# A change to a kernel

A Trainium2 kernel in raw Bass. Each change is traced through the code before it is run; then its result is given, and at the end why.

## The inputs

From the reference program:

~~~python
kernel_name = 'mk_seq_postln_d2_jaxref_r8_f1b0a7'
~~~

The reference program's inputs, by name, type and shape:

~~~text
L0_attn_x: float32 [8, 512, 128]
L0_attn_ln_w: float32 [128]
L0_attn_ln_b: float32 [128]
L0_attn_Wq: float32 [128, 64]
L0_attn_Wk: float32 [128, 64]
L0_attn_Wv: float32 [128, 128]
L0_attn_gk_w1: float32 [128, 16]
L0_attn_gk_w2: float32 [16, 64]
L0_attn_gk_b2: float32 [64]
L0_attn_Wg: float32 [128, 128]
L0_attn_rms_w: float32 [8]
L0_attn_Wo: float32 [128, 128]
L0_attn_W1: float32 [128, 256]
L0_attn_b1: float32 [256]
L0_attn_W2: float32 [256, 128]
L0_attn_b2: float32 [128]
L0_ffn_router_w: float32 [8, 128]
L0_ffn_experts_bias: float32 [8]
L0_ffn_w1: float32 [8, 128, 256]
L0_ffn_w3: float32 [8, 128, 256]
L0_ffn_w2: float32 [8, 256, 128]
L0_ffn_sw1: float32 [1, 128, 256]
L0_ffn_sw3: float32 [1, 128, 256]
L0_ffn_sw2: float32 [1, 256, 128]
L1_attn_w_qkv: float32 [384, 128]
L1_attn_w_fc: float32 [128, 128]
L1_attn_b_fc: float32 [128]
L1_attn_gamma: float32 [128]
L1_attn_beta: float32 [128]
L1_ffn_w1: float32 [128, 512]
L1_ffn_b1: float32 [512]
L1_ffn_w2: float32 [512, 128]
L1_ffn_b2: float32 [128]
~~~

## The kernel

This version passes the check below. Parts that the changes do not touch are left out, as marked.

~~~python
from contextlib import ExitStack
import concourse.bass as bass
from concourse import mybir
F32 = mybir.dt.float32
F32R = mybir.dt.float32r
I32 = mybir.dt.int32
U32 = mybir.dt.uint32
ALU = mybir.AluOpType
ACT = mybir.ActivationFunctionType
AX = mybir.AxisListType
P = 128
HEAD = 4
EPS = 1e-5
GATE_NORM = 16.0
def at(n):
    return HEAD + (max(n, 0) if isinstance(n, int) else n)
def build(nc, a, out):
    B, T, D = a["L0_attn_x"].shape
    assert D == P and B % 2 == 0
    TILES = T // P
# ... lines 21 to 24 left out
    E, _, HID = a["L0_ffn_w1"].shape
    HALVES = HID // P
    UNITS = (E + 1) * HALVES
# ... lines 28 to 31 left out
    with ExitStack() as ctx:
        def sb(name, shape, dt=F32):
            return ctx.enter_context(nc.sbuf_tensor(name, shape, dt))
        starts = {"pe": [], "act": [], "dve": [], "pool": []}
        def sem(name, engine=None):
            s = ctx.enter_context(nc.semaphore(name))
            if engine:
                starts[engine].append(s)
            return s
        apart = ctx.enter_context(nc.semaphore("apart"))
        def wait_apart(eng, s, value):
            eng.wait_ge(s, value)
            eng.sem_inc(apart, 1)
# ... lines 45 to 57 left out
        def there(b):
            return not isinstance(b, int) or 0 <= b < B
        bank = [ctx.enter_context(nc.psum_tensor(f"bank{i}", [P, 512], F32)) for i in range(8)]
        ident = sb("ident", [P, P])
        ones = sb("ones", [P, P])
        head_mean = sb("head_mean", [P, P])
        eps_row = sb("eps_row", [P, TILES])
        minus_half = sb("minus_half", [P, TILES])
# ... lines 66 to 72 stand in the diff
        gk_b = sb("gk_b", [HK, 1])
        b1_col = sb("b1_col", [P, MLP0])
        b2_col = sb("b2_col", [P, 1])
        ebias = sb("ebias", [P, E])
        f_b1 = sb("f_b1", [P, MLP1])
        f_b2 = sb("f_b2", [P, 1])
        bfc = sb("bfc", [P, P])
        gamma = sb("gamma", [P, P])
# ... lines 81 to 91 left out
        r_raw = sb("r_raw", [E, P])
        r_hi = sb("r_hi", [P, E], F32R)
        r_lo = sb("r_lo", [P, E], F32R)
# ... lines 95 to 100 left out
        R = sb("R", [P, B, TILES, P])
        gate = sb("gate", [P, B, T])
        rms_o = R[:, :, :, :].rearrange("p b j d -> p b (j d)")
        work = sb("work", [P, 24, T])
        workr = sb("workr", [P, 16, T], F32R)
        def buf(i):
            return work[:, i, :]
        def tok(i):
            return work[:, i, :].rearrange("p (j d) -> p j d", d=P)
        def bufr(i):
            return workr[:, i, :]
        wq_raw, wk_raw, wo_raw = buf(8)[:, 0:HK], buf(8)[:, HK:2 * HK], buf(9)[:, 0:P]
        gkw1, gkw1_t, gkw2 = buf(10)[:, 0:LOWR], work[0:LOWR, 11, 0:P], work[0:LOWR, 11, P:P + HK]
        w_raw = work[:, 12:16, :].rearrange("p n t -> p (n t)")[:, 0:NB0 * P].rearrange("p (n c) -> p n c", c=P)
        w_fold = work[:, 16:20, :].rearrange("p n t -> p (n t)")[:, 0:NB0 * P].rearrange("p (n c) -> p n c", c=P)
        EXPERTS = (E + 1) * HID
        UP1, DN1 = 3 * EXPERTS, 3 * EXPERTS + MLP1 * P
# ... lines 118 to 135 left out
        prep_dve = sem("prep_dve", "dve")
# ... lines 137 to 187 left out
        def flat(t):
            return t[:, :, :].rearrange("p a b -> p (a b)")
        def project(pe, o, start_col, x_hi, x_lo, start=True, stop=True):
            hi, lo = late(start_col)
            return mm3(pe, o, hi, lo, x_hi, x_lo, start=start, stop=stop)
        def mm3(pe, o, weight_hi, weight_lo, x_hi, x_lo, start=True, stop=True):
            pe.matmul(o, weight_hi, x_hi, start=start, stop=False)
            pe.matmul(o, weight_hi, x_lo, start=False, stop=False)
            return pe.matmul(o, weight_lo, x_hi, start=False, stop=stop)
        def turn_tiles(pe, o, x):
            for j in range(TILES):
                m = pe.transpose(o[:, j * P:(j + 1) * P], x(j), ident[:, :])
            return m
        class Norm:
            def __init__(self, name):
# ... lines 203 to 208 left out
                self.ready = sem(f"{name}_ready", "dve")
        def norm_moments(dve, n, b, x):
            for j in range(TILES):
                dve.bn_stats(n.stats[:, j, :], x[:, j, :]).then_inc(n.moments_ready, 1)
            wait_apart(dve, n.moments_ready, at((TILES + 1) * b + TILES))
            for j in range(TILES):
                i = dve.bn_aggr(n.moments[:, j, :], n.stats[:, j, :])
            i.then_inc(n.moments_ready, 1)
        def norm_rstd(pool, n, b):
            pool.wait_ge(n.moments_ready, at((TILES + 1) * (b + 1)))
            pool.tensor_tensor(n.var_eps[:, :], n.moments[:, :, 1], eps_row[:, :], ALU.add).then_inc(n.rstd_ready, 1)
            pool.wait_ge(n.rstd_ready, at(2 * b + 1))
            pool.tensor_tensor(n.rstd[:, :], n.var_eps[:, :], minus_half[:, :], ALU.pow).then_inc(n.rstd_ready, 1)
        def norm_apply(dve, n, b, o, x):
            dve.wait_ge(n.rstd_ready, at(2 * b + 2))
            for j in range(TILES):
                i = dve.tensor_scalar(o[:, j, :], x[:, j, :], n.moments[:, j, 0:1], n.rstd[:, j:j + 1],
                                      ALU.subtract, ALU.mult)
            i.then_inc(n.ready, 1)
# ... lines 228 to 277 left out
        def gla_loads(sp, load):
            with sp.Fori(1, B // 2) as i:
                b = 2 * i
                for r in range(2):
                    sp.wait_ge(g_norm.ready, at(b + r - 1))
                    load(b + r, r)
        def gla_pe(pe):
            def step(s, r):
# ... lines 286 to 302 left out
                if there(s):
                    pe.wait_ge(g_norm.ready, at(s + 1))
                    pe.wait_ge(g_ln_ready, at(s - 1))
                    turn_tiles(pe, bank[0], lambda j: g_xhat[r][:, j, :]).then_inc(g_turned, 1)
# ... lines 307 to 366 left out
        def gla_dve(dve):
            def step(s, r):
# ... lines 369 to 372 left out
                if there(b):
                    dve.wait_ge(g_v_ready, at(b + 1))
                    for k in range(DK):
                        dve.wait_ge(g_k_done, at(DK * b + k + 1))
                        dve.scalar_tensor_tensor(out=g_kv[k][:, :], in0=bank[4 + k][:, :], scalar=w_bias[:, K0 + k:K0 + k + 1],
                                                 in1=g_v[:, :], op0=ALU.add, op1=ALU.mult).then_inc(g_kv_ready, 1)
# ... lines 379 to 381 left out
                if there(b):
# ... lines 383 to 385 left out
                    dve.scalar_tensor_tensor(out=g_ls[:, :], in0=g_z[:, :], scalar=0.0, in1=g_log[:, :],
                                             op0=ALU.min, op1=ALU.subtract).then_inc(g_ls_ready, 1)
# ... lines 388 to 395 left out
                if there(b):
                    for k in range(DK):
# ... lines 398 to 404 left out
                        dve.scalar_tensor_tensor(out=g_S[k][:, :], in0=bank[Q_BANK[k]][:, :],
                                                 scalar=w_bias[:, Q0 + k:Q0 + k + 1], in1=g_S[k][:, :],
                                                 op0=ALU.add, op1=ALU.mult).then_inc(g_qS_ready, 1)
            pipelined(dve, step, 2)
        def gla_pool(pool):
            def step(s, r):
# ... lines 411 to 418 left out
                if there(s - 2):
                    pool.wait_ge(g_r_ready, at(s - 1))
                    pool.tensor_tensor(rms_o[:, s - 2, :], g_o[r][:, :], g_r[:, :], ALU.mult).then_inc(g_rms_ready, 1)
                if there(b):
# ... lines 423 to 428 left out
                    pool.tensor_tensor(g_o[1 - r][:, :], g_S[0][:, :], g_S[2][:, :], ALU.add).then_inc(g_o_ready, 1)
                if there(s):
                    for half, raw in enumerate((gate[:, s, :], rms_o[:, s, :])):
                        pool.wait_ge(late_hi, at(2 * s + half + 1))
                        pool.tensor_tensor(w_late_lo[:, half * B + s, :], raw, w_late_hi[:, half * B + s, :].bitcast(F32),
                                           ALU.subtract).then_inc(late_lo, 1)
# ... lines 435 to 467 left out
        h_out = Norm("h_out")
        def mid_sync(sp):
            def load(b, r):
                sp.dma_start(h_x[r][:, :, :], a["L0_attn_x"][b].rearrange("(j p) d -> p j d", p=P)).then_inc(h_loaded[r], 16)
            for r in range(2):
                sp.wait_ge(g_norm.ready, at(B - 1 + r))
# ... lines 474 to 479 left out
        def mid_pe(pe):
            def step(s, r):
# ... lines 482 to 489 left out
                if there(b):
                    pe.wait_ge(h_norm.ready, at(b + 1))
                    pe.wait_ge(h_lo_ready, at(b))
                    turn_tiles(pe, bank[2], lambda j: h_xhat[:, j, :]).then_inc(h_turned, 1)
# ... lines 494 to 502 left out
                if there(b):
                    pe.wait_ge(h_y_ready, at(b + 1))
                    pe.wait_ge(h_x1_ready, at(b))
                    turn_tiles(pe, bank[1], lambda j: h_y[:, j * P:(j + 1) * P]).then_inc(h_y_turned, 1)
# ... lines 507 to 514 left out
                if there(b):
                    pe.wait_ge(h_y2_ready, at(b + 1))
                    pe.wait_ge(h_acc_ready, at(b))
                    turn_tiles(pe, bank[6], lambda j: h_y2[:, j * P:(j + 1) * P]).then_inc(h_y2_turned, 1)
            pipelined(pe, step, 3)
        def mid_act(act):
            def step(s, r):
# ... lines 522 to 525 left out
                if there(b):
                    act.wait_ge(h_wo_done, at(b + 1))
                    act.wait_ge(h_y_turned, at(b))
                    act.activation(h_y[:, :], bank[0][:, :], ACT.Copy).then_inc(h_y_ready, 1)
                b = s - 2
                if there(b):
                    act.wait_ge(h_turned, at(b + 1))
                    act.wait_ge(h_up_done, at(MLP0 * b))
                    act.activation(h_hi[:, :], bank[2][:, :], ACT.Copy).then_inc(h_hi_ready, 1)
# ... lines 535 to 539 left out
                if there(s):
                    act.wait_ge(h_og_ready, at(s + 1))
                    act.wait_ge(h_wo_done, at(s - 1))
                    act.activation(h_oghi[r][:, :], h_og[:, :], ACT.Copy).then_inc(h_oghi_ready, 1)
# ... lines 544 to 551 left out
        def mid_dve(dve):
            def step(s, r):
                b = s - 1
                if there(b):
# ... lines 556 to 558 left out
                    dve.tensor_tensor(flat(h_x1), bank[1][:, :], flat(h_x[1 - r]), ALU.add).then_inc(h_x1_ready, 1)
# ... lines 560 to 562 left out
                if there(b):
                    dve.wait_ge(h_hi_ready, at(b + 1))
                    dve.wait_ge(h_up_done, at(MLP0 * b))
                    dve.tensor_tensor(h_lo[:, :], bank[2][:, :], h_hi[:, :].bitcast(F32), ALU.subtract).then_inc(h_lo_ready, 1)
                if there(s):
                    dve.wait_ge(h_tanh_ready, at(s + 1))
                    dve.scalar_tensor_tensor(out=h_gs[:, :], in0=h_tanh[:, :], scalar=1.0, in1=gate[:, s, :],
                                             op0=ALU.add, op1=ALU.mult).then_inc(h_gs_ready, 1)
# ... lines 571 to 573 left out
                    dve.tensor_tensor(h_og[:, :], h_gs[:, :], rms_o[:, s, :], ALU.mult).then_inc(h_og_ready, 1)
                b = s - 1
                if there(b):
                    dve.wait_ge(h_turned, at(b))
                    norm_apply(dve, h_norm, b, h_xhat, h_x1)
                b = s - 3
                if there(b):
                    dve.wait_ge(h_y2_turned, at(b + 1))
                    dve.wait_ge(h_xx_ready, at(b + 1))
                    dve.wait_ge(h_out.ready, at(b))
                    dve.tensor_tensor(flat(h_acc), bank[6][:, :], R[:, b, :, :].rearrange("p a b -> p (a b)"),
                                      ALU.add).then_inc(h_acc_ready, 1)
                    dve.wait_ge(h_acc_ready, at(b + 1))
                    norm_moments(dve, h_out, b, h_acc)
# ... lines 588 to 594 left out
                if there(b):
                    norm_apply(dve, h_out, b, R[:, b, :, :], h_acc)
            pipelined(dve, step, 3)
        def mid_pool(pool):
            def step(s, r):
                b = s - 1
                if there(b):
                    norm_rstd(pool, h_norm, b)
                    pool.wait_ge(h_x1_ready, at(b + 1))
                    pool.tensor_tensor(R[:, b, :, :].rearrange("p a b -> p (a b)"), flat(h_x[1 - r]), flat(h_x1), ALU.add)\
                        .then_inc(h_xx_ready, 1)
                if there(s):
                    pool.wait_ge(h_oghi_ready, at(s + 1))
                    pool.wait_ge(h_wo_done, at(s - 1))
                    pool.tensor_tensor(h_oglo[r][:, :], h_og[:, :], h_oghi[r][:, :].bitcast(F32), ALU.subtract)\
                        .then_inc(h_oglo_ready, 1)
                b = s - 3
                if there(b):
                    norm_rstd(pool, h_out, b)
                b = s - 2
                if there(b):
                    for c in range(MLP0):
                        pool.wait_ge(h_uphi_ready, at(MLP0 * b + c + 1))
                        pool.wait_ge(h_down_done, at(b - 1))
                        pool.tensor_tensor(h_uplo[c][r][:, :], h_up[c][:, :], h_uphi[c][r][:, :].bitcast(F32), ALU.subtract)\
                            .then_inc(h_uplo_ready, 1)
            pipelined(pool, step, 3)
        DOWN_LAG = 3
        RING = 4
        assert (2 * UNITS) % RING == 0
        m_x = [tok(0), tok(1)]
        m_hi, m_lo = [bufr(0), bufr(1)], [bufr(2), bufr(3)]
        m_logit = sb("m_logit", [P, TILES, E])
        m_top = sb("m_top", [P, TILES, 8])
        m_top_i = sb("m_top_i", [P, TILES, 8], U32)
        m_top_f = sb("m_top_f", [P, TILES, 2])
        m_diff = sb("m_diff", [P, TILES])
        m_th = sb("m_th", [P, TILES])
# ... lines 633 to 642 stand in the diff
        m_loaded = [sem(f"m_loaded{i}") for i in range(2)]
        m_turned = sem("m_turned", "pe")
        m_hi_ready = sem("m_hi_ready", "act")
        m_lo_ready = sem("m_lo_ready", "dve")
        m_logit_done = sem("m_logit_done", "pe")
        m_logit_ready = sem("m_logit_ready", "dve")
        m_chain = sem("m_chain", "dve")
# ... lines 650 to 655 stand in the diff
        m_silu_ready = sem("m_silu_ready", "act")
        m_sc_ready = sem("m_sc_ready", "dve")
        m_prod_ready = sem("m_prod_ready", "dve")
        m_phi_ready = sem("m_phi_ready", "act")
        m_plo_ready = sem("m_plo_ready", "pool")
        m_down_done = sem("m_down_done", "pe")
        m_y_ready = sem("m_y_ready", "act")
        m_y_turned = sem("m_y_turned", "pe")
        m_acc_ready = sem("m_acc_ready", "dve")
        m_out = Norm("m_out")
        ROUTED = E * HALVES
        CHAIN = 8
        def moe_sync(sp):
            for r in range(2):
                sp.wait_ge(h_out.ready, at(r + 1))
                sp.wait_ge(h_xx_ready, at(B - 1 + r))
                sp.dma_start(m_x[r][:, :, :], R[:, r, :, :]).then_inc(m_loaded[r], 16)
# ... lines 673 to 680 stand in the diff
        def moe_pe(pe):
            pe.wait_ge(h_out.ready, at(B))
# ... lines 683 to 702 stand in the diff
                slots, before = units(s, r), units(s - 1, 1 - r)
                for u in range(UNITS):
                    if there(b):
                        if u == 0:
                            pe.wait_ge(m_lo_ready, at(b + 1))
                        up(b, u, q)
                        if u >= HALVES and u % HALVES == 0:
                            if u == HALVES:
                                pe.wait_ge(m_cwlo_ready, at(b + 1))
                            weight(b, u // HALVES - 1, q)
# ... lines 713 to 765 stand in the diff
                if there(b):
                    phi(b, UNITS - 1, slots[UNITS - 1])
            pipelined(act, step, 2)
# ... lines 769 to 837 stand in the diff
                b = s - 1
# ... lines 839 to 847 stand in the diff
            pipelined(pool, step, 2)
        c_x = [tok(0), tok(1)]
        c_hi, c_lo = [bufr(0), bufr(1)], [bufr(2), bufr(3)]
        c_qhi, c_qlo = [bufr(4), bufr(5)], [bufr(6), bufr(7)]
        c_xsum = buf(13)[:, 0:P]
        c_z = [buf(14 + i)[:, 0:P] for i in range(2)]
        c_xb = tok(2)
        c_max, c_bias, c_den, c_rden, c_att = [sb(f"c_{n}", [P, TILES]) for n in ("max", "bias", "den", "rden", "att")]
        c_exp = [buf(3 + j) for j in range(TILES)]
# ... lines 857 to 882 left out
        def att_sync(sp):
            for r in range(2):
                sp.wait_ge(m_out.ready, at(B - 1 + r))
                sp.dma_start(c_x[r][:, :, :], R[:, r, :, :]).then_inc(c_loaded[r], 16)
            with sp.Fori(1, B // 2) as i:
                b = 2 * i
                for r in range(2):
                    sp.wait_ge(c_xbeta_ready, at(b + r - 1))
                    sp.wait_ge(c_xsum_done, at(b + r - 1))
                    sp.dma_start(c_x[r][:, :, :], R[:, b + r, :, :]).then_inc(c_loaded[r], 16)
        def att_pe(pe):
            pe.wait_ge(m_out.ready, at(B))
            def step(s, r):
                if there(s):
                    pe.wait_ge(c_loaded[r], 8 * (s - r) + 16)
                    pe.wait_ge(c_lo_ready, at(s))
                    turn_tiles(pe, bank[0], lambda j: c_x[r][:, j, :]).then_inc(c_turned, 1)
# ... lines 900 to 904 left out
                for j in range(TILES):
# ... lines 906 to 912 left out
                    if j == 1 and there(s):
                        pe.wait_ge(c_lo_ready, at(s + 1))
                        pe.wait_ge(c_qlo_ready, at(s))
                        mm3(pe, bank[1][:, :], qk_hi[:, :], qk_lo[:, :], c_hi[r][:, :], c_lo[r][:, :]).then_inc(c_q_done, 1)
# ... lines 917 to 920 left out
        def att_act(act):
            def step(s, r):
                if there(s):
                    act.wait_ge(c_turned, at(s + 1))
                    act.wait_ge(c_score_done, at(TILES * (s - 1)))
                    act.activation(c_hi[r][:, :], bank[0][:, :], ACT.Copy).then_inc(c_hi_ready, 1)
                    act.wait_ge(c_xsum_done, at(s + 1))
                    act.wait_ge(c_z_done, at(s))
                    act.activation(c_xsum[:, :], bank[2][:, 0:P], ACT.Copy).then_inc(c_xsum_ready, 1)
                b = s - 1
                for j in range(TILES):
                    if there(b):
                        act.wait_ge(c_bias_ready, at(TILES * b + j + 1))
                        act.wait_ge(c_att_ready, at(b))
                        act.activation(c_exp[j][:, :], bank[4 + j][:, :], ACT.Exp, bias=c_bias[:, j:j + 1], scale=SCALE,
                                       accum_out=c_den[:, j:j + 1]).then_inc(c_exp_ready, 1)
                    if j == 1 and there(s):
                        act.wait_ge(c_q_done, at(s + 1))
                        act.activation(c_qhi[r][:, :], bank[1][:, :], ACT.Copy).then_inc(c_qhi_ready, 1)
                        act.wait_ge(c_z_done, at(s + 1))
                        act.wait_ge(c_h_ready, at(s - 1))
                        act.activation(c_z[r][:, :], bank[3][:, 0:P], ACT.Copy).then_inc(c_z_ready, 1)
            pipelined(act, step, 2)
        def att_dve(dve):
            def step(s, r):
# ... lines 946 to 965 left out
                if there(s - 2):
                    dve.wait_ge(c_hg_ready, at(s - 1))
                    dve.wait_ge(c_xbeta_ready, at(s - 1))
                    dve.wait_ge(c_out.ready, at(s - 2))
                    dve.tensor_tensor(flat(c_acc), flat(c_hg), flat(c_xbeta[r]), ALU.add).then_inc(c_acc_ready, 1)
                    dve.wait_ge(c_acc_ready, at(s - 1))
                    norm_moments(dve, c_out, s - 2, c_acc)
                if there(b):
# ... lines 974 to 976 left out
                    dve.tensor_tensor(c_att[:, :], c_den[:, :], c_rden[:, :], ALU.mult).then_inc(c_att_ready, 1)
# ... lines 978 to 980 left out
                    dve.wait_ge(c_inner.ready, at(b))
# ... lines 982 to 990 left out
        def att_pool(pool):
            def row(x):
                return x[:, :].unsqueeze(1).broadcast_to([P, TILES, P])
            def step(s, r):
                b = s - 1
                if there(s - 2):
                    pool.wait_ge(c_inner.ready, at(s - 1))
                    pool.wait_ge(c_acc_ready, at(s - 2))
                    pool.tensor_tensor(c_hg[:, :, :], c_hhat[:, :, :], row(gamma), ALU.mult).then_inc(c_hg_ready, 1)
                if there(s):
                    pool.wait_ge(c_loaded[r], 8 * (s - r) + 16)
                    pool.wait_ge(c_h_ready, at(s))
                    pool.tensor_tensor(c_xb[:, :, :], c_x[r][:, :, :], row(bfc), ALU.add).then_inc(c_xb_ready, 1)
                    pool.wait_ge(c_acc_ready, at(s - 1))
                    pool.tensor_tensor(c_xbeta[r][:, :, :], c_x[r][:, :, :], row(beta), ALU.add).then_inc(c_xbeta_ready, 1)
                if there(s - 2):
                    norm_rstd(pool, c_out, s - 2)
                if there(b):
                    norm_rstd(pool, c_inner, b)
# ... lines 1010 to 1031 left out
        def mlp_sync(sp):
            def load(b, r):
                wait_apart(sp, c_out.ready, at(b + 1))
                sp.dma_start(f_x[r][:, :, :], R[:, b, :, :]).then_inc(f_loaded[r], 16)
            def store(b, r):
                wait_apart(sp, f_out.ready, at(b + 1))
# ... lines 1038 to 1052 left out
        def mlp_pe(pe):
            pe.wait_ge(c_out.ready, at(B))
            def step(s, r):
                if there(s):
                    pe.wait_ge(f_loaded[r], 8 * (s - r) + 16)
                    pe.wait_ge(f_lo_ready, at(s))
                    turn_tiles(pe, bank[0], lambda j: f_x[r][:, j, :]).then_inc(f_turned, 1)
# ... lines 1060 to 1074 left out
                if there(b):
                    pe.wait_ge(f_y_ready, at(b + 1))
                    pe.wait_ge(f_acc_ready, at(b))
                    turn_tiles(pe, bank[2], lambda j: f_y[:, j * P:(j + 1) * P]).then_inc(f_y_turned, 1)
            pipelined(pe, step, 2)
        def mlp_act(act):
            def step(s, r):
                if there(s):
                    act.wait_ge(f_turned, at(s + 1))
                    act.wait_ge(f_up_done, at(MLP1 * s))
                    act.activation(f_hi[:, :], bank[0][:, :], ACT.Copy).then_inc(f_hi_ready, 1)
                b = s - 1
                if there(b):
                    act.wait_ge(f_down_done, at(b + 1))
                    act.wait_ge(f_y_turned, at(b))
                    act.activation(f_y[:, :], bank[1][:, :], ACT.Identity, bias=f_b2[:, :]).then_inc(f_y_ready, 1)
                if there(s):
                    for c in range(MLP1):
                        act.wait_ge(f_up_done, at(MLP1 * s + c + 1))
                        act.wait_ge(f_uplo_ready, at(MLP1 * s + c - 1))
                        act.activation(f_up[c % 2][:, :], bank[4 + c][:, :], ACT.Gelu, bias=f_b1[:, c:c + 1])\
                           .then_inc(f_gelu_ready, 1)
            pipelined(act, step, 2)
        def mlp_dve(dve):
            def step(s, r):
                if there(s):
                    dve.wait_ge(f_hi_ready, at(s + 1))
                    dve.wait_ge(f_up_done, at(MLP1 * s))
                    dve.tensor_tensor(f_lo[:, :], bank[0][:, :], f_hi[:, :].bitcast(F32), ALU.subtract).then_inc(f_lo_ready, 1)
                    for c in range(MLP1):
                        dve.wait_ge(f_gelu_ready, at(MLP1 * s + c + 1))
                        dve.wait_ge(f_down_done, at(s - 1))
                        dve.tensor_copy(f_uphi[c][r][:, :], f_up[c % 2][:, :]).then_inc(f_uphi_ready, 1)
                b, q = s - 1, 1 - r
                if there(b):
                    dve.wait_ge(f_y_turned, at(b + 1))
                    dve.wait_ge(f_out.ready, at(b))
                    dve.tensor_tensor(flat(f_acc), bank[2][:, :], flat(f_x[q]), ALU.add).then_inc(f_acc_ready, 1)
                    dve.wait_ge(f_acc_ready, at(b + 1))
                    norm_moments(dve, f_out, b, f_acc)
                    if not isinstance(b, int) or b >= 2:
                        dve.wait_ge(f_stored[q], 8 * (b - q))
                    norm_apply(dve, f_out, b, f_res[q], f_acc)
            pipelined(dve, step, 3)
        def mlp_pool(pool):
            def step(s, r):
                if there(s):
                    for c in range(MLP1):
                        pool.wait_ge(f_uphi_ready, at(MLP1 * s + c + 1))
                        pool.wait_ge(f_down_done, at(s - 1))
                        pool.tensor_tensor(f_uplo[c][r][:, :], f_up[c % 2][:, :], f_uphi[c][r][:, :].bitcast(F32), ALU.subtract)\
                            .then_inc(f_uplo_ready, 1)
                if there(s - 1):
                    norm_rstd(pool, f_out, s - 1)
# ... lines 1129 to 1143 left out
            moe_sync(sp)
            att_sync(sp)
            mlp_sync(sp)
        @block.gpsimd
        def _(pool):
            open_semaphores(pool, "pool")
            pool.memset(ident[:, :], 0.0).then_inc(pool_chain, 1)
# ... lines 1151 to 1156 stand in the diff
            pool.affine_select(out=ident[:, :], in_=ident[:, :], compare_op=ALU.not_equal, fill=1.0, base=0,
                               pattern=[[-1, P]], channel_multiplier=1).then_inc(pool_chain, 1)
            hm = head_mean[:, :].rearrange("p (h v) -> p h v", v=DV)
            pool.affine_select(out=hm, in_=hm, compare_op=ALU.is_ge, fill=0.0, base=0,
                               pattern=[[-DV, H], [0, DV]], channel_multiplier=1).then_inc(pool_chain, 1)
            pool.wait_ge(pool_chain, at(8))
            pool.affine_select(out=hm, in_=hm, compare_op=ALU.is_ge, fill=0.0, base=DV - 1,
                               pattern=[[DV, H], [0, DV]], channel_multiplier=-1).then_inc(pool_chain, 1)
            pool.tensor_copy(iota_e[:, :], iota_i[:, :]).then_inc(const_made, 1)
# ... lines 1166 to 1169 left out
            pool.wait_ge(h_out.ready, at(B))
            moe_pool(pool)
            pool.wait_ge(m_out.ready, at(B))
            att_pool(pool)
            pool.wait_ge(c_out.ready, at(B))
            mlp_pool(pool)
        @block.vector
        def _(dve):
            open_semaphores(dve, "dve")
            dve.wait_ge(early, 16 * len(EARLY))
            def by_key(w, k):
                return w.rearrange("d (h k) -> d k h", k=DK)[:, k, :].unsqueeze(2)
            for k in range(DK):
                dve.tensor_scalar(w_raw[:, Q0 + k, :].rearrange("d (h v) -> d h v", v=DV),
                                  by_key(wq_raw[:, :], k).broadcast_to([P, H, DV]), float(DK) ** -0.5, None, ALU.mult)
                dve.tensor_copy(w_raw[:, K0 + k, :].rearrange("d (h v) -> d h v", v=DV),
                                by_key(wk_raw[:, :], k).broadcast_to([P, H, DV]))
            dve.tensor_scalar(wo_scaled[:, :], wo_raw[:, :], rms_col[:, :], 0.5, ALU.mult, ALU.mult).then_inc(prep_dve, 1)
            dve.wait_ge(pool_chain, at(9))
# ... lines 1189 to 1195 stand in the diff
            for i in range(P // HK):
# ... lines 1197 to 1202 stand in the diff
            dve.tensor_copy(flat(w_hi), flat(w_fold)).then_inc(prep_dve, 1)
            dve.wait_ge(prep_dve, at(6))
            dve.tensor_tensor(wo_lo[:, :], wo_scaled[:, :], wo_hi[:, :].bitcast(F32), ALU.subtract)
            dve.tensor_tensor(flat(w_lo), flat(w_fold), flat(w_hi).bitcast(F32), ALU.subtract).then_inc(prep_dve, 1)
            dve.wait_ge(prep_pe, at(3))
            dve.tensor_copy(w_bias[:, V:UP0], bank[2][:, V:UP0])
            dve.tensor_tensor(w_bias[0:HK, GK:GK + 1], bank[2][0:HK, GK:GK + 1], gk_b[:, :], ALU.add)
            dve.tensor_tensor(w_bias[:, UP0:NB0], bank[2][:, UP0:NB0], b1_col[:, :], ALU.add).then_inc(prep_dve, 1)
# ... lines 1211 to 1214 left out
            dve.tensor_copy(r_hi[:, :], bank[3][:, 0:E]).then_inc(prep_dve, 1)
            dve.wait_ge(prep_dve, at(9))
            dve.tensor_tensor(r_lo[:, :], bank[3][:, 0:E], r_hi[:, :].bitcast(F32), ALU.subtract)
            dve.tensor_copy(qk_hi[:, :], bank[4][:, 0:P]).then_inc(prep_dve, 1)
            dve.wait_ge(prep_dve, at(10))
            dve.tensor_tensor(qk_lo[:, :], bank[4][:, 0:P], qk_hi[:, :].bitcast(F32), ALU.subtract)
            dve.tensor_copy(fc_t[:, :], bank[5][:, 0:P]).then_inc(prep_dve, 1)
            dve.wait_ge(prep_pe, at(5))
            dve.tensor_copy(vfc[:, :], bank[6][:, 0:P]).then_inc(prep_dve, 1)
# ... lines 1224 to 1228 left out
        def _(act):
            open_semaphores(act, "act")
            act.preload_act_table_set("natural_log_exp_and_others")
            act.wait_ge(prep_dve, at(8))
# ... lines 1233 to 1239 left out
            act.wait_ge(h_out.ready, at(B))
            moe_act(act)
            act.preload_act_table_set("exp_and_others")
            act.wait_ge(m_out.ready, at(B))
            att_act(act)
            act.preload_act_table_set("gelu_and_others")
            act.wait_ge(c_out.ready, at(B))
            mlp_act(act)
        @block.tensor
        def _(pe):
# ... lines 1250 to 1252 left out
            pe.transpose(bank[0][0:LOWR, 0:P], gkw1[:, :], ident[:, :]).then_inc(prep_pe, 1)
            pe.wait_ge(prep_dve, at(3))
            pe.matmul(bank[1][:, 0:HK], gkw1_t[:, :], gkw2[:, :], start=True, stop=True).then_inc(prep_pe, 1)
            pe.wait_ge(prep_dve, at(4))
# ... lines 1257 to 1259 left out
            pe.wait_ge(prep_dve, at(8))
# ... lines 1261 to 1265 left out
            pe.transpose(bank[5][:, 0:P], fc_raw[:, :], ident[:, :]).then_inc(prep_pe, 1)
            pe.wait_ge(prep_dve, at(11))
            pe.matmul(bank[6][:, 0:P], qkv_raw[:, 2, :], fc_t[:, :], start=True, stop=True).then_inc(prep_pe, 1)
            pe.wait_ge(prep_dve, at(12))
# ... lines 1270 to 1294 left out
~~~

## The check

Each version is built for the chip and then run in the instruction-level simulator with its race detector on. The run must end, and the outputs must be finite and agree with the reference within bounds. A version can fail by a data race, a semaphore race, a deadlock, NaN or inf, wrong values, a read of memory that it has not written, or a refusal by the build. The simulator fills memory that was never written with NaN and refuses most reads of bytes that still belong to an earlier tile. The race detector takes semaphore waits and drains, with what follows from them, as order. Queue order serves between TensorE's matmuls and transposes, except in the row-tile case below; on another engine it does not order a compute instruction's write after an earlier compute instruction's read, whatever the distance. It also counts as data races, when nothing orders them, two engines on one PSUM bank and 32-partition quadrant, reads included; two matmuls from different row tiles of one tiling mode into one bank and quadrant; and two Pool instructions in which different Q7 cores both read or both write the same 16 partitions, the cores being counted from each operand's start partition. A wait on an engine's compute instruction covers its earlier compute instructions. Most reads of SBUF or PSUM bytes last written under another tensor's name are refused, padding included.

## Change 1, to the kernel above

~~~diff
--- before.py
+++ after.py
@@ -66,7 +66,9 @@
         iota_i = sb("iota_i", [P, E], I32)
         iota_e = sb("iota_e", [P, E])
         spread_k = sb("spread_k", [HK, DK, P], F32R)
-        pick_e = sb("pick_e", [E, E, P], F32R)
+        LO_ROW = 32
+        pick_raw = sb("pick_raw", [LO_ROW + E, E])
+        pick_e = sb("pick_e", [LO_ROW + E, E, P], F32R)
         ln_w = sb("ln_w", [P, 1])
         ln_b = sb("ln_b", [P, 1])
         rms_col = sb("rms_col", [P, 1])
@@ -633,10 +635,10 @@
         m_w = sb("m_w", [P, 2, TILES])
         m_one = [sb(f"m_one{i}", [P, TILES, E]) for i in range(2)]
         m_part = [sb(f"m_part{i}", [P, TILES, E]) for i in range(2)]
-        m_cw = sb("m_cw", [P, TILES, E])
-        m_cwhi, m_cwlo = [[workr[0:E, i, :] for i in pair] for pair in ((4, 5), (6, 7))]
-        m_silu, m_prod = [buf(2), buf(3)], [buf(4), buf(5)]
-        m_sc, m_y = buf(6), buf(7)
+        m_cw = sb("m_cw", [P, TILES, LO_ROW + E])
+        m_parts = [workr[0:LO_ROW + E, i, :] for i in (4, 5)]
+        m_silu, m_sc, m_prod = [buf(2), buf(3)], [buf(9), buf(10)], [buf(4), buf(5), buf(11), buf(12)]
+        m_y = buf(7)
         m_phi = [bufr(8 + i) for i in range(RING)]
         m_plo = [bufr(12 + i) for i in range(RING)]
         m_acc = tok(8)
@@ -650,6 +652,7 @@
         m_th_ready = sem("m_th_ready", "act")
         m_cw_turned = sem("m_cw_turned", "pe")
         m_cwhi_ready = sem("m_cwhi_ready", "dve")
+        m_gate_done = sem("m_gate_done", "pe")
         m_cwlo_ready = sem("m_cwlo_ready", "dve")
         m_up_done = sem("m_up_done", "pe")
         m_cw_done = sem("m_cw_done", "pe")
@@ -673,8 +676,7 @@
             with sp.Fori(1, B // 2) as i:
                 b = 2 * i
                 for r in range(2):
-                    wait_apart(sp, m_acc_ready, at(b + r - 1))
-                    wait_apart(sp, h_out.ready, at(b + r + 1))
+                    wait_apart(sp, m_turned, at(b + r - 1))
                     sp.dma_start(m_x[r][:, :, :], R[:, b + r, :, :]).then_inc(m_loaded[r], 16)
         def units(s, r):
             return [((1 - r) * UNITS + u) % RING for u in range(UNITS)]
@@ -683,20 +685,19 @@
             def up(b, u, q):
                 e, c = divmod(u, HALVES)
                 pe.wait_ge(m_prod_ready, at(UNITS * b + u - 1))
-                project(pe, bank[2 + u % 2][:, :], e * HID + c * P, m_hi[q], m_lo[q])
+                project(pe, bank[2 + u % 2][:, :], e * HID + c * P, m_hi[q], m_lo[q]).then_inc(m_gate_done, 1)
                 project(pe, bank[4 + u % 2][:, :], EXPERTS + e * HID + c * P, m_hi[q], m_lo[q])\
                     .then_inc(m_up_done, 1)
             def weight(b, e, q):
                 pe.wait_ge(m_sc_ready, at(ROUTED * b + HALVES * e))
-                pe.matmul(bank[1][:, :], pick_e[:, e, :], m_cwhi[q][:, :], start=True, stop=False)
-                pe.matmul(bank[1][:, :], pick_e[:, e, :], m_cwlo[q][:, :], start=False, stop=True).then_inc(m_cw_done, 1)
-            def down(b, u, slot):
+                pe.matmul(bank[1][:, :], pick_e[:, e, :], m_parts[q][:, :], start=True, stop=True).then_inc(m_cw_done, 1)
+            def down(b, u, slot, q):
                 e, c = divmod(u, HALVES)
                 pe.wait_ge(m_phi_ready, at(UNITS * b + u + 1))
                 pe.wait_ge(m_plo_ready, at(UNITS * b + u + 1))
                 if u == 0:
-                    pe.wait_ge(m_y_ready, at(b))
-                project(pe, bank[6][:, :], 2 * EXPERTS + e * HID + c * P, m_phi[slot], m_plo[slot],
+                    pe.wait_ge(m_y_ready, at(b - 1))
+                project(pe, bank[6 + q][:, :], 2 * EXPERTS + e * HID + c * P, m_phi[slot], m_plo[slot],
                         start=u == 0, stop=u == UNITS - 1).then_inc(m_down_done, 1)
             def step(s, r):
                 b, q = s - 1, 1 - r
@@ -713,53 +714,53 @@
                     v = u - DOWN_LAG
                     if v < 0:
                         if there(s - 2):
-                            down(s - 2, UNITS + v, before[v])
+                            down(s - 2, UNITS + v, before[v], r)
                     elif there(b):
-                        down(b, v, slots[v])
-                    if u == 5 and there(s - 2):
-                        pe.wait_ge(m_y_ready, at(s - 1))
-                        pe.wait_ge(m_logit_ready, at(s - 1))
-                        turn_tiles(pe, bank[7], lambda j: m_y[:, j * P:(j + 1) * P]).then_inc(m_y_turned, 1)
-                    if u == 7 and there(s):
+                        down(b, v, slots[v], q)
+                    if u == 1 and there(s):
                         pe.wait_ge(m_loaded[r], 8 * (s - r) + 16)
                         pe.wait_ge(m_cwlo_ready, at(s))
                         turn_tiles(pe, bank[0], lambda j: m_x[r][:, j, :]).then_inc(m_turned, 1)
-                    if u == 10 and there(s):
+                    if u == 4 and there(s - 2):
+                        pe.wait_ge(m_y_ready, at(s - 1))
+                        pe.wait_ge(m_lo_ready, at(s + 1) if there(s) else at(s))
+                        turn_tiles(pe, bank[0], lambda j: m_y[:, j * P:(j + 1) * P]).then_inc(m_y_turned, 1)
+                    if u == 7 and there(s):
                         pe.wait_ge(m_lo_ready, at(s + 1))
                         pe.wait_ge(m_acc_ready, at(s - 1))
                         for j in range(TILES):
-                            m = mm3(pe, bank[7][:, j * E:(j + 1) * E], m_hi[r][:, j * P:(j + 1) * P],
+                            m = mm3(pe, bank[0][:, j * E:(j + 1) * E], m_hi[r][:, j * P:(j + 1) * P],
                                     m_lo[r][:, j * P:(j + 1) * P], r_hi[:, :], r_lo[:, :])
                         m.then_inc(m_logit_done, 1)
                     if u == 15 and there(s):
-                        pe.wait_ge(m_chain, at(CHAIN * s + CHAIN))
+                        wait_apart(pe, m_chain, at(CHAIN * s + CHAIN))
                         for j in range(TILES):
-                            m = pe.transpose(bank[0][0:E, j * P:(j + 1) * P], m_cw[:, j, :], ident[:, :])
+                            m = pe.transpose(bank[0][0:LO_ROW + E, j * P:(j + 1) * P], m_cw[:, j, :], ident[:, :])
                         m.then_inc(m_cw_turned, 1)
             pipelined(pe, step, 2)
         def moe_act(act):
             def phi(b, u, slot):
                 act.wait_ge(m_prod_ready, at(UNITS * b + u + 1))
                 act.wait_ge(m_down_done, at(UNITS * b + u + 1 - RING))
-                act.activation(m_phi[slot][:, :], m_prod[u % 2][:, :], ACT.Copy).then_inc(m_phi_ready, 1)
+                act.activation(m_phi[slot][:, :], m_prod[slot][:, :], ACT.Copy).then_inc(m_phi_ready, 1)
             def step(s, r):
                 b = s - 1
                 slots = units(s, r)
                 for u in range(UNITS):
                     if there(b):
-                        act.wait_ge(m_up_done, at(UNITS * b + u + 1))
+                        act.wait_ge(m_gate_done, at(UNITS * b + u + 1))
                         act.wait_ge(m_prod_ready, at(UNITS * b + u - 1))
                         act.activation(m_silu[u % 2][:, :], bank[2 + u % 2][:, :], ACT.Silu).then_inc(m_silu_ready, 1)
                         if u >= 1:
                             phi(b, u - 1, slots[u - 1])
+                    if u == 2 and there(s):
+                        act.wait_ge(m_turned, at(s + 1))
+                        act.wait_ge(m_up_done, at(UNITS * (s - 1)))
+                        act.activation(m_hi[r][:, :], bank[0][:, :], ACT.Copy).then_inc(m_hi_ready, 1)
                     if u == 3 and there(s - 2):
                         act.wait_ge(m_down_done, at(UNITS * (s - 1)))
                         act.wait_ge(m_y_turned, at(s - 2))
-                        act.activation(m_y[:, :], bank[6][:, :], ACT.Copy).then_inc(m_y_ready, 1)
-                    if u == 8 and there(s):
-                        act.wait_ge(m_turned, at(s + 1))
-                        act.wait_ge(m_up_done, at(UNITS * (s - 1)))
-                        act.activation(m_hi[r][:, :], bank[0][:, :], ACT.Copy).then_inc(m_hi_ready, 1)
+                        act.activation(m_y[:, :], bank[6 + r][:, :], ACT.Copy).then_inc(m_y_ready, 1)
                     if u == 12 and there(s):
                         act.wait_ge(m_chain, at(CHAIN * s + 2))
                         act.activation(m_th[:, :], m_diff[:, :], ACT.Tanh, scale=0.5).then_inc(m_th_ready, 1)
@@ -769,69 +770,89 @@
         def moe_dve(dve):
             def wide(x):
                 return x.unsqueeze(2).broadcast_to([P, TILES, E])
-            def step(s, r):
-                b = s - 1
-                def link(i, n):
+            def routing(s, r, u):
+                def so_far(n):
+                    wait_apart(dve, m_chain, at(CHAIN * s + n))
+                if u == 8:
+                    dve.wait_ge(m_logit_done, at(s + 1))
+                    dve.tensor_tensor(m_logit[:, :, :], bank[0][:, 0:TILES * E].rearrange("p (j e) -> p j e", e=E),
+                                      ebias[:, :].unsqueeze(1).broadcast_to([P, TILES, E]), ALU.add)\
+                       .then_inc(m_logit_ready, 1)
+                if u == 9:
+                    wait_apart(dve, m_logit_ready, at(s + 1))
+                    for j in range(TILES):
+                        i = dve.max(m_top[:, j, :], m_logit[:, j, :])
                     i.then_inc(m_chain, 1)
-                    wait_apart(dve, m_chain, at(CHAIN * s + n))
+                if u == 10:
+                    so_far(1)
+                    dve.tensor_tensor(m_diff[:, :], m_top[:, :, 0], m_top[:, :, 1], ALU.subtract).then_inc(m_chain, 1)
+                    for j in range(TILES):
+                        i = dve.max_index(m_top_i[:, j, :], m_top[:, j, :], m_logit[:, j, :])
+                    i.then_inc(m_chain, 1)
+                if u == 11:
+                    so_far(3)
+                    dve.tensor_copy(m_top_f[:, :, :], m_top_i[:, :, 0:2]).then_inc(m_chain, 1)
+                if u == 12:
+                    so_far(4)
+                    for n in range(2):
+                        i = dve.tensor_tensor(m_one[n][:, :, :], iota_e[:, :].unsqueeze(1).broadcast_to([P, TILES, E]),
+                                              wide(m_top_f[:, :, n]), ALU.is_equal)
+                    i.then_inc(m_chain, 1)
+                if u == 13:
+                    dve.wait_ge(m_th_ready, at(s + 1))
+                    dve.tensor_scalar(m_w[:, 0, :], m_th[:, :], 0.5, 0.5, ALU.mult, ALU.add)
+                    dve.tensor_scalar(m_w[:, 1, :], m_th[:, :], -0.5, 0.5, ALU.mult, ALU.add).then_inc(m_chain, 1)
+                    so_far(6)
+                    for n in range(2):
+                        i = dve.tensor_tensor(m_part[n][:, :, :], m_one[n][:, :, :], wide(m_w[:, n, :]), ALU.mult)
+                    i.then_inc(m_chain, 1)
+                if u == 14:
+                    so_far(7)
+                    for start in (0, LO_ROW):
+                        i = dve.tensor_tensor(m_cw[:, :, start:start + E], m_part[0][:, :, :], m_part[1][:, :, :], ALU.add)
+                    i.then_inc(m_chain, 1)
+                if u == 16:
+                    dve.wait_ge(m_cw_turned, at(s + 1))
+                    dve.wait_ge(m_cw_done, at(E * (s - 1)))
+                    dve.tensor_copy(m_parts[r][:, :], bank[0][0:LO_ROW + E, :]).then_inc(m_cwhi_ready, 1)
+                if u == 17:
+                    dve.wait_ge(m_cwhi_ready, at(s + 1))
+                    low = m_parts[r][LO_ROW:LO_ROW + E, :]
+                    dve.tensor_tensor(low, bank[0][LO_ROW:LO_ROW + E, :], low.bitcast(F32), ALU.subtract)\
+                       .then_inc(m_cwlo_ready, 1)
+            def step(s, r):
+                b = s - 1
+                slots = units(s, r)
                 for u in range(UNITS):
                     if there(b):
                         x = m_silu[u % 2][:, :]
                         dve.wait_ge(m_silu_ready, at(UNITS * b + u + 1))
                         if u >= HALVES:
                             dve.wait_ge(m_cw_done, at(E * b + (u - HALVES) // HALVES + 1))
-                            dve.wait_ge(m_prod_ready, at(UNITS * b + u))
-                            dve.tensor_tensor(m_sc[:, :], bank[1][:, :], x, ALU.mult).then_inc(m_sc_ready, 1)
+                            dve.wait_ge(m_prod_ready, at(UNITS * b + u - 1))
+                            dve.tensor_tensor(m_sc[u % 2][:, :], bank[1][:, :], x, ALU.mult).then_inc(m_sc_ready, 1)
                             dve.wait_ge(m_sc_ready, at(ROUTED * b + u - HALVES + 1))
-                            x = m_sc[:, :]
-                        dve.wait_ge(m_plo_ready, at(UNITS * b + u - 1))
-                        dve.wait_ge(m_phi_ready, at(UNITS * b + u - 1))
-                        dve.tensor_tensor(m_prod[u % 2][:, :], bank[4 + u % 2][:, :], x, ALU.mult).then_inc(m_prod_ready, 1)
-                    if u == 6 and there(s - 2):
-                        dve.wait_ge(m_y_turned, at(s - 1))
-                        dve.wait_ge(m_out.ready, at(s - 2))
-                        dve.tensor_tensor(flat(m_acc), bank[7][:, :], flat(m_x[r]), ALU.add).then_inc(m_acc_ready, 1)
-                        dve.wait_ge(m_acc_ready, at(s - 1))
-                        norm_moments(dve, m_out, s - 2, m_acc)
-                    if u == 8 and there(s - 2):
-                        norm_apply(dve, m_out, s - 2, R[:, s - 2, :, :], m_acc)
-                    if u == 9 and there(s):
+                            x = m_sc[u % 2][:, :]
+                        dve.wait_ge(m_up_done, at(UNITS * b + u + 1))
+                        dve.wait_ge(m_plo_ready, at(UNITS * b + u + 1 - RING))
+                        dve.wait_ge(m_phi_ready, at(UNITS * b + u + 1 - RING))
+                        dve.tensor_tensor(m_prod[slots[u]][:, :], bank[4 + u % 2][:, :], x, ALU.mult).then_inc(m_prod_ready, 1)
+                    if u == 2 and there(s):
                         dve.wait_ge(m_hi_ready, at(s + 1))
                         dve.tensor_tensor(m_lo[r][:, :], bank[0][:, :], m_hi[r][:, :].bitcast(F32), ALU.subtract)\
                            .then_inc(m_lo_ready, 1)
-                    if u == 11 and there(s):
-                        dve.wait_ge(m_logit_done, at(s + 1))
-                        dve.tensor_tensor(m_logit[:, :, :], bank[7][:, 0:TILES * E].rearrange("p (j e) -> p j e", e=E),
-                                          ebias[:, :].unsqueeze(1).broadcast_to([P, TILES, E]), ALU.add)\
-                           .then_inc(m_logit_ready, 1)
-                        wait_apart(dve, m_logit_ready, at(s + 1))
-                        for j in range(TILES):
-                            i = dve.max(m_top[:, j, :], m_logit[:, j, :])
-                        link(i, 1)
-                        link(dve.tensor_tensor(m_diff[:, :], m_top[:, :, 0], m_top[:, :, 1], ALU.subtract), 2)
-                        for j in range(TILES):
-                            i = dve.max_index(m_top_i[:, j, :], m_top[:, j, :], m_logit[:, j, :])
-                        link(i, 3)
-                        link(dve.tensor_copy(m_top_f[:, :, :], m_top_i[:, :, 0:2]), 4)
-                        for n in range(2):
-                            i = dve.tensor_tensor(m_one[n][:, :, :], iota_e[:, :].unsqueeze(1).broadcast_to([P, TILES, E]),
-                                                  wide(m_top_f[:, :, n]), ALU.is_equal)
-                        link(i, 5)
-                    if u == 13 and there(s):
-                        dve.wait_ge(m_th_ready, at(s + 1))
-                        dve.tensor_scalar(m_w[:, 0, :], m_th[:, :], 0.5, 0.5, ALU.mult, ALU.add)
-                        link(dve.tensor_scalar(m_w[:, 1, :], m_th[:, :], -0.5, 0.5, ALU.mult, ALU.add), 6)
-                        for n in range(2):
-                            i = dve.tensor_tensor(m_part[n][:, :, :], m_one[n][:, :, :], wide(m_w[:, n, :]), ALU.mult)
-                        link(i, 7)
-                        link(dve.tensor_tensor(m_cw[:, :, :], m_part[0][:, :, :], m_part[1][:, :, :], ALU.add), 8)
-                    if u == 16 and there(s):
-                        dve.wait_ge(m_cw_turned, at(s + 1))
-                        dve.wait_ge(m_cw_done, at(E * (s - 1)))
-                        dve.tensor_copy(m_cwhi[r][:, :], bank[0][0:E, :]).then_inc(m_cwhi_ready, 1)
-                        dve.wait_ge(m_cwhi_ready, at(s + 1))
-                        dve.tensor_tensor(m_cwlo[r][:, :], bank[0][0:E, :], m_cwhi[r][:, :].bitcast(F32), ALU.subtract)\
-                           .then_inc(m_cwlo_ready, 1)
+                    if u == 5 and there(s - 2):
+                        dve.wait_ge(m_y_turned, at(s - 1))
+                        dve.wait_ge(m_out.ready, at(s - 2))
+                        dve.tensor_tensor(flat(m_acc), bank[0][:, :], R[:, s - 2, :, :].rearrange("p a b -> p (a b)"),
+                                          ALU.add).then_inc(m_acc_ready, 1)
+                    if u == 6 and there(s - 2):
+                        dve.wait_ge(m_acc_ready, at(s - 1))
+                        norm_moments(dve, m_out, s - 2, m_acc)
+                    if u == 7 and there(s - 2):
+                        norm_apply(dve, m_out, s - 2, R[:, s - 2, :, :], m_acc)
+                    if there(s):
+                        routing(s, r, u)
             pipelined(dve, step, 2)
         def moe_pool(pool):
             def step(s, r):
@@ -839,9 +860,10 @@
                 slots = units(s, r)
                 for u in range(UNITS):
                     if there(b):
+                        slot = slots[u]
                         pool.wait_ge(m_phi_ready, at(UNITS * b + u + 1))
                         pool.wait_ge(m_down_done, at(UNITS * b + u + 1 - RING))
-                        pool.tensor_tensor(m_plo[slots[u]][:, :], m_prod[u % 2][:, :], m_phi[slots[u]][:, :].bitcast(F32),
+                        pool.tensor_tensor(m_plo[slot][:, :], m_prod[slot][:, :], m_phi[slot][:, :].bitcast(F32),
                                            ALU.subtract).then_inc(m_plo_ready, 1)
                     if u == 6 and there(s - 2):
                         norm_rstd(pool, m_out, s - 2)
@@ -1151,6 +1173,7 @@
             pool.memset(ones[:, :], 1.0).then_inc(pool_chain, 1)
             pool.memset(head_mean[:, :], 1.0 / DV).then_inc(pool_chain, 1)
             pool.memset(eps_row[:, :], EPS).then_inc(pool_chain, 1)
+            pool.memset(m_cw[:, :, :], 0.0)
             pool.memset(minus_half[:, :], -0.5).then_inc(pool_chain, 1)
             pool.iota(iota_i[:, :], pattern=[[1, E]], base=0, channel_multiplier=0).then_inc(pool_chain, 1)
             pool.wait_ge(pool_chain, at(6))
@@ -1189,7 +1212,8 @@
             for k in range(DK):
                 dve.tensor_copy(spread_k[:, k, :].rearrange("p (h v) -> p h v", v=DV),
                                 by_key(ident[0:HK, 0:HK], k).broadcast_to([HK, H, DV]))
-            dve.tensor_copy(pick_e[:, :, :], ident[0:E, 0:E].unsqueeze(2).broadcast_to([E, E, P])).then_inc(prep_dve, 1)
+            dve.tensor_tensor(pick_raw[:, :], ident[0:LO_ROW + E, 0:E], ident[0:LO_ROW + E, LO_ROW:LO_ROW + E], ALU.add)\
+               .then_inc(prep_dve, 1)
             dve.wait_ge(prep_pe, at(1))
             dve.tensor_copy(gkw1_t[:, :], bank[0][0:LOWR, 0:P]).then_inc(prep_dve, 1)
             dve.wait_ge(prep_pe, at(2))
@@ -1197,6 +1221,7 @@
                 g = dve.tensor_copy(w_raw[:, GK, i * HK:(i + 1) * HK], bank[1][:, 0:HK])
             g.then_inc(prep_dve, 1)
             dve.wait_ge(prep_dve, at(4))
+            dve.tensor_copy(pick_e[:, :, :], pick_raw[:, :].unsqueeze(2).broadcast_to([LO_ROW + E, E, P]))
             dve.tensor_scalar(flat(w_fold), flat(w_raw), ln_w[:, :], None, ALU.mult).then_inc(prep_dve, 1)
             dve.wait_ge(prep_dve, at(5))
             dve.tensor_copy(wo_hi[:, :], wo_scaled[:, :])
~~~

### Trace

1. Hunks in order.
 - Constants: `pick_raw` [40, E] is new, and `pick_e` grows to 40 rows.
 - Buffers: `m_cw` is widened to 40 columns. `m_parts` replaces `m_cwhi`/`m_cwlo`. `m_sc` takes bufs 9 and 10, and `m_prod` takes bufs 4, 5, 11 and 12. New semaphore `m_gate_done` (pe).
 - `moe_sync`: the reload waits on `m_turned` only.
 - `moe_pe`: gate increments, one routing matmul, down into bank 6+q, and bank 0 for x, y, logits and cw. Places move to u = 1, 4 and 7; cw stays at 15.
 - `moe_act`: Silu on `m_gate_done`, hi at u=2, y at u=3.
 - `moe_dve`: routing is spread over u = 8 to 17, and the residual comes from `R`.
 - `moe_pool`: indexing by slot.
 - Preparation: `m_cw` memset, `pick_raw`, then `pick_e`.

2. Sizes. `u == 17` must occur and slots must keep their phase. The `UNITS` expression with E=8 and HALVES=2 would give 18. The old code used `u == 16` and banks 4 to 7 serve TILES=4. Below UNITS stands for at least 18, and the finding of step 8 does not depend on it.

3. Preparation. Is `pick_raw` written before `pick_e` reads it? `prep_dve` counts wo_scaled 1, pick_raw 2, gkw1_t 3, GK 4. The copy follows `dve.wait_ge(prep_dve, at(4))`, so the write has landed. Rows 0..7 are identity, and rows 32..39 are identity through `ident[..., LO_ROW:LO_ROW + E]`. Rows 8..31 are zero in both slices. The `pick_e` copy has no increment of its own, but the next DVE instruction increments to 5 and covers it. The `m_cw` memset sits before the `minus_half` increment, so `pool_chain` at 6 covers it and DVE's `at(9)` wait orders DVE after it. Columns 8..31 are therefore written zeros, not NaN.

4. Routing parts. The transpose puts 40 rows in bank 0. DVE copies all 40 to `m_parts[r]` rounded, then waits for `m_cwhi_ready` and rewrites rows 32..39 with bank minus high. All operands start at partition 32 there, a legal quadrant start. The single matmul adds high and low through K=40. Could DVE overwrite parts that PE still reads from two batches back? `dve.wait_ge(m_cw_done, at(E * (s - 1)))` means batch s-2's weights are all done. Closed.

5. Bank 0 in a middle step, s=4.
 - u=1 writes x after `m_cwlo_ready` at(4), so batch 3's cw readers are done.
 - ACT reads it at u=2, and DVE reads it after `m_hi_ready`.
 - u=4 writes y of batch 2 after `m_lo_ready` at(5), which follows both reads.
 - DVE adds at u=5 and raises `m_acc_ready` to 3. PE's u=7 waits at(3) and writes logits.
 - DVE reads them at u=8. PE's u=15 waits for chain 8, behind that read.
 
 The chain counts 1 (u9), 2 and 3 (u10), 4, 5, 6 and 7 (u13), 8 (u14), which matches CHAIN. No two engines are in the bank together.

6. Gate, products and down.
 - Gate banks 2/3 are rewritten only after `m_prod_ready` at u-1, so Silu of u-2 is done.
 - `m_sc[u % 2]` has the same wait. `m_prod[slot]` waits for phi and plo at u+1-RING, the slot's previous user.
 - Down for batch b starts in bank 6+q after `m_y_ready` at(b-1), so batch b-2's evacuation is over. Batch s-2 has parity r, and both `down(s - 2, ..., r)` and `bank[6 + r]` agree.

7. Removed waits. The x reload dropped `h_out.ready`, but `m_turned` comes from PE, which began with `pe.wait_ge(h_out.ready, at(B))`. The old `m_acc_ready` wait guarded the residual read of `m_x`, and that read is now from `R`. DVE's write of `R` at u=7 follows the wait on `m_acc_ready` at u=6, closing write after read. Earlier users of bufs 9 to 12 in the mid phase are in left-out lines.

8. Now the tail, where the new conditional sits: `pe.wait_ge(m_lo_ready, at(s + 1) if there(s) else at(s))`. What does it ask for at each draining step? The increment stands under `if u == 2 and there(s)` in `moe_dve`, once per batch, and nothing else printed raises it. The total is thus B above HEAD.
 - s=B-1: `there(s)` holds and the wait is at(B), which is met.
 - s=B: `there(s)` is false and the wait is at(B), also met. Batch B-1's cw readers are covered by `m_cwlo_ready` at(B) at u=HALVES.
 - s=B+1: `there(s - 2)` is `there(B - 1)`, true, and the wait is at(B+1), one more than DVE ever gives.

9. Is s=B+1 really reached with integers? `pipelined` itself is left out. Batch B-1's y is turned only where s-2=B-1, and later phases wait for `m_out.ready` at(B), so that step must run. A symbolic s there would make `there(s)` true and ask at(s+1) = at(B+2), which is no better. Could the opening give a spare count? `open_semaphores` is left out, but `at` adds HEAD, and one spare count would let every ordinary wait, such as `m_lo_ready` at(b+1) before `up`, pass a batch early. The passing version's exact waits leave no room for it.

10. Consequence. PE stops at u=4 of s=B+1. `m_y_turned` stays one short, DVE stops at u=5 on `m_y_turned` at(B), `m_out.ready` never reaches at(B), and the attention phase never starts. The old line asked `m_logit_ready` at(s-1) = at(B) there, which was satisfiable.

11. Weighing. The new operands and shapes hold up, and the bank, slot and routing orders close. The wait at s=B+1 is unsatisfiable on every schedule, so the forecast is a hang at the end of the mixture phase. What remains open is an earlier race through left-out buffer users, which is less likely.

Verdict before the run: it deadlocks (chance of passing: 4 in 100).

### Result

The version deadlocked.

~~~text
DeadlockException: Deadlock detected!
simulate(): machine quiescent with 15 timeline(s) still parked — deadlock:
  The program has branches, so an instruction said to be still to come may never run.
  Core 0: PE is stuck at I-7282 (Matmult, kernel.py:201): m_lo_ready (Sem178) is 12 and must be >= 13. Everything found on this core that adds to it has run; DVE I-2853 (TensorTensor, kernel.py:842) is the last in program order.
  Core 0: PL is stuck at I-1078 (TensorTensor, kernel.py:221): m_out_moments_ready (Sem198) is 39 and must be >= 44. DVE I-3343 (BNStats, kernel.py:214) would add 1, but comes 2 instructions after I-3340, where DVE is stuck; 4 more instructions would add to it.
  Core 0: SP is stuck at I-187 (DMACopy, kernel.py:908): m_out_ready (Sem200) is 11 and must be >= 12. DVE I-3357 (TensorScalarPtr, kernel.py:227) would add 1, but comes 14 instructions 
~~~

## Trying a fix

Step 8 already found this fault. PE is parked at `turn_tiles` on `m_lo_ready`, 12 against 13: with HEAD 4, that is at(8) against at(9), so B is 8 and s is B+1. DVE and `m_out` starve as step 10 says. The SP line is cut. A repair must cap the tail wait at B.

~~~diff
--- before.py
+++ after.py
@@ -724,5 +724,5 @@
                     if u == 4 and there(s - 2):
                         pe.wait_ge(m_y_ready, at(s - 1))
-                        pe.wait_ge(m_lo_ready, at(s + 1) if there(s) else at(s))
+                        pe.wait_ge(m_lo_ready, at(s + 1) if there(s) else at(B))
                         turn_tiles(pe, bank[0], lambda j: m_y[:, j * P:(j + 1) * P]).then_inc(m_y_turned, 1)
                     if u == 7 and there(s):
~~~

Both draining steps now ask for at(B), the total DVE supplies. The last y turn reuses bank 0 safely: its wait on `m_y_ready` follows every down of batch B-1, hence all its products, and DVE issues those after the previous residual add. No count or buffer changes. The remaining risk is a race in the last step or at the phase change, through left-out users of buffers 9 to 12, that the deadlock hid. Chance of passing: 87 in 100.

The patched version passed the check.

The pass confirms the cap at B and shows no race or second fault behind the deadlock; it was not run on a chip. The forecast says that DVE issues all products of batch B-1 after the previous residual add; those of u = 0 to 5 come before it, but the last, u = UNITS - 1, comes after, which suffices. This cures the fault and gives up nothing. Its fear about buffers 9 to 12 was a guess at left-out lines.

## Why change 1 failed

The deciding rule comes from the code and the message: a wait may not ask for more than the total of the increments. Before the change, the y transposes used bank 7 and waited on `m_logit_ready` at(s-1), which every draining step could meet.

A chip would hang too: the Trainium skill's page "Debugging Trainium Hangs" names unsatisfiable semaphore waits as a cause of hangs.

The trace in hindsight. The forecast before the first run was right: step 8 decided it, and step 10 traced the chain on to `m_out.ready`. One clause of step 10 is too broad: "the attention phase never starts" holds for PE, ACT and Pool, which wait for `m_out.ready` at(B) before it, and for DVE, which is stuck in the mixture phase, but SP had passed its first attention load, which asks only at(B-1), and is stuck at the second. Step 9 rested on the left-out `pipelined` and `open_semaphores`; the result settles both, since s=B+1 was reached and no spare count was there. Step 7 left the earlier users of buffers 9 to 12 open; the patched version, which differs from the failing one only in this wait, passed.

To carry over. When a wait that runs in a software pipeline's draining steps is indexed by the step, evaluate it at the last step that runs it and compare it with the total of increments, which stops growing after the last batch.
